# A change to a kernel

A Trainium2 kernel in raw Bass. Each change is traced through the code before it is run; then its result is given, and at the end why.

## The inputs

From the reference program:

~~~python
kernel_name = 'mk_adaln_d4_jaxref_r8_7a2975'
~~~

The reference program's inputs, by name, type and shape:

~~~text
L0_attn_x: float32 [8, 256, 128]
L0_attn_W_qkv: float32 [128, 384]
L0_attn_b_qkv: float32 [384]
L0_attn_W_out: float32 [128, 128]
L0_attn_b_out: float32 [128]
L0_ffn_norm1_w: float32 [128]
L0_ffn_norm2_w: float32 [128]
L0_ffn_Wq: float32 [128, 128]
L0_ffn_Wdkv: float32 [64, 128]
L0_ffn_Wuk: float32 [128, 64]
L0_ffn_Wuv: float32 [128, 64]
L0_ffn_Wo: float32 [128, 128]
L0_ffn_ln_g: float32 [64]
L0_ffn_ln_b: float32 [64]
L0_ffn_gate_w: float32 [4, 128]
L0_ffn_gate_b: float32 [4]
L0_ffn_W1: float32 [4, 512, 128]
L0_ffn_b1: float32 [4, 512]
L0_ffn_W2: float32 [4, 128, 512]
L0_ffn_b2: float32 [4, 128]
L0_c: float32 [8, 128]
L0_wmod: float32 [128, 768]
L1_attn_Wq: float32 [128, 128]
L1_attn_bq: float32 [128]
L1_attn_Wk: float32 [128, 128]
L1_attn_bk: float32 [128]
L1_attn_Wv: float32 [128, 128]
L1_attn_bv: float32 [128]
L1_attn_Wo: float32 [128, 128]
L1_attn_bo: float32 [128]
L1_attn_entropy_ema: float32 [16]
L1_attn_entropy_threshold: float32 [16]
L1_ffn_router_w: float32 [32, 128]
L1_ffn_router_bias: float32 [32]
L1_ffn_gate_w: float32 [32, 128, 128]
L1_ffn_up_w: float32 [32, 128, 128]
L1_ffn_down_w: float32 [32, 128, 128]
L1_ffn_sgate_w: float32 [512, 128]
L1_ffn_sup_w: float32 [512, 128]
L1_ffn_sdown_w: float32 [128, 512]
L1_c: float32 [8, 128]
L1_wmod: float32 [128, 768]
L2_attn_wq: float32 [128, 128]
L2_attn_bq: float32 [128]
L2_attn_wk: float32 [128, 128]
L2_attn_bk: float32 [128]
L2_attn_wv: float32 [128, 128]
L2_attn_bv: float32 [128]
L2_attn_wo: float32 [128, 128]
L2_attn_bo: float32 [128]
L2_ffn_proj: float32 [128, 16]
L2_ffn_C1: float32 [16, 64]
L2_ffn_Win1: float32 [129, 64]
L2_ffn_Wout1: float32 [512, 64]
L2_ffn_C2: float32 [16, 64]
L2_ffn_Win2: float32 [513, 64]
L2_ffn_Wout2: float32 [128, 64]
L2_c: float32 [8, 128]
L2_wmod: float32 [128, 768]
L3_attn_ln_gamma: float32 [128]
L3_attn_ln_beta: float32 [128]
L3_attn_w_qkv: float32 [128, 3072]
L3_attn_w_out: float32 [1024, 128]
L3_ffn_gate_w: float32 [1, 128, 8]
L3_ffn_experts: float32 [8, 128, 128]
L3_c: float32 [8, 128]
L3_wmod: float32 [128, 768]
~~~

## The kernel

This version passes the check below. Parts that the changes do not touch are left out, as marked.

~~~python
import numpy as np
from contextlib import ExitStack
import concourse.bass as bass
from concourse import mybir
F32 = mybir.dt.float32
BF16 = mybir.dt.bfloat16
F16 = mybir.dt.float16
I32 = mybir.dt.int32
U32 = mybir.dt.uint32
ALU = mybir.AluOpType
ACT = mybir.ActivationFunctionType
AX = mybir.AxisListType
P = 128
B, S, D = 8, 256, 128
# ... lines 15 to 24 left out
HD3 = 64
NG3 = H // 2
E0, C0 = 4, 4
E1, TOP1, SH1 = 32, 4, 4
EA = E1 + SH1
TILES1 = 96
PER_GROUP = 4
GROUPS1 = TILES1 // PER_GROUP
RING1 = 3
SHARED1 = SH1 * B // 2
PICKS1 = B * T * TOP1
DOWN_AT = 3 * D + 2 * E1 + 2 * EA * P
E2, R2, O2 = 16, 64, 4
E3 = 8
M3 = S // E3
ROUNDS3 = 8
LN_EPS, RMS_EPS = 1e-5, 1e-6
CLIP3 = 1e-6
MASKED = -1e30
SEARCH_LO = -2.0 ** -6
SEARCH_SPAN = 1.0 + 2.0 ** -5
# ... lines 46 to 52 stand in the diff
GROUP_WORDS = 4 * S // 2
QUADS = H // 4
QUICK_STEPS = 3
PSEUDO = 64.0
DAMPED = 0.85
# ... lines 58 to 64 stand in the diff
PASSES = {**dict.fromkeys(PHASES, B), "l1_ffn": PAIRS, "l2_ffn": PAIRS, "l3_ffn": 1, "l3_out": PAIRS}
ONCE = dict.fromkeys(PHASES, 1)
ATTN = [("wmod", 3 * D), ("wq", D), ("wk", D), ("wv", D), ("bq", 1), ("bk", 1),
        ("bv", D), ("wo", D), ("bo", D)]
ROPE = [("cosq", S), ("sinq", S), ("cosk", S), ("sink", S)]
COLUMNS = {
    "l0_attn": ATTN,
    "l0_ffn": [("wmod", 3 * D), ("n1", D), ("n2", D), ("wq", D), ("wqr", D), ("wdkv", 64),
               ("lng", 64), ("lnb", 64), ("wuk", D), ("wukr", D), ("wuv", D), ("wo", D),
               ("gate", E0), ("gateb", E0), ("w1", E0 * C0 * P), ("b1", E0 * C0), ("w2", E0 * C0 * D), ("b2", E0 * D)] + ROPE,
    "l1_attn": ATTN + [("ema", H), ("thr", H)],
    "l1_ffn": [("wmod", 3 * D), ("router", E1), ("routerb", E1), ("gate", EA * P), ("up", EA * P), ("down", EA * D)],
    "l2_attn": ATTN,
    "l2_ffn": [("wmod", 3 * D), ("proj", E2), ("c12", 2 * R2), ("win1", R2), ("win1b", 1),
               ("wout1", O2 * P), ("win2", O2 * P), ("win2b", 1), ("wout2", D)],
    "l3_attn": [("wmod", 3 * D), ("gamma", D), ("beta", D), ("wqk", NG3 * 4 * P), ("wv", H * HD3), ("wo", NG3 * D)] + ROPE,
    "l3_ffn": [("wmod", 3 * D), ("gate", E3), ("experts", E3 * D)],
}
CONSTS = [("ident", P),
          ("first", E0), ("order8", LEFT), ("karange", E2), ("kinv", E2), ("expert1", 1)]
def offsets(cols):
# ... lines 86 to 91 left out
    def __init__(self, sem, per, passes=PASSES, before=0):
        self.sem, self.per = sem, per
        self.base = {}
        total = before
        for ph in PHASES:
# ... lines 97 to 121 left out
ROUNDS = GROUP // COL_GROUPS
# ... lines 123 to 135 left out
    def __init__(self, sem, per, first=0):
        self.sem, self.per, self.first = sem, per, first
    def __call__(self, m, n):
        return (m - self.first) * self.per + n
def adaln_program(nc, x_in, c_in, const_in, ali_in, weights_in, out):
    ctx = ExitStack()
    with ctx:
# ... lines 143 to 163 left out
        def W(ph, name, rows=P):
# ... lines 165 to 207 left out
        big = sb("big", [P, ROWS1, S])
        small = [sb(f"small{i}", [P, T * E1]) for i in range(10)]
        hid = sb("hid", [P, 2, C0, T * P])
        keep, aim, low, mid, neg_mid, above, counts = (
            sb(n, [P, ROWS1]) for n in ("keep", "aim", "low", "mid", "neg_mid", "above", "counts"))
        mid_p = sb("mid_p", [P, ROWS1])
        start_half = sb("start_half", [P, ROWS1])
# ... lines 215 to 217 left out
        part, enough = (small[7][:, i * ROWS1:(i + 1) * ROWS1] for i in range(2))
        largest = small[8][:].rearrange("p (j e) -> p j e", e=LEFT)
        left, short = (small[9][:, i * ROWS1:(i + 1) * ROWS1] for i in range(2))
# ... lines 221 to 299 left out
        colsum = sb("colsum", [P, B, E3])
# ... lines 301 to 374 left out
        past = tail1[:, 6144:6400].rearrange("p (j e) -> p j e", e=LEFT)
        z_of, z_slope = tail1[:, 6400:6432], tail1[:, 6432:6464]
        same_head, in_head = tail1[:, 6464:6592], tail1[:, 6592:6608]
        gates1 = flat(probs[:])[:, 0:B * D]
        k_tokens = flat(probs[:])[:, 1024:1282].rearrange("p (t n) -> p t n", t=T)
        gram, k_sums = flat(probs[:])[:, 1282:1410], flat(probs[:])[:, 1410:1426]
        spread_q = nb[:].rearrange("p t d -> p (t d)")
        guesses = [flat(hb[:])[:, 64 * i:64 * (i + 1)].rearrange("p (u j) -> p u j", u=2) for i in range(3)]
        mean1, var1 = flat(hb[:])[:, 192:224], flat(hb[:])[:, 224:256]
        start_arg, start_step = neg_mid, mid
        sums_of = lambda b: colmax[:, ROWS1 * (b % 4):ROWS1 * (b % 4 + 1)].rearrange("p (h t) -> p h t", t=T)
        shift1, scale1 = (colsum[:].rearrange("p b e -> p (b e)")[:, i * B:(i + 1) * B] for i in range(2))
        tokens1 = O[:, 0, 0:T * D].rearrange("p (t d) -> p t d", t=T)
        kept_sum = O[:, 0, T * D:T * D + H * T].rearrange("p (t h) -> p t h", t=T)
        ones_at = lambda b: slice((HD + 1) * H * (b % 4), (HD + 1) * H * (b % 4 + 1))
        values_of = lambda b, t: V[:, t, ones_at(b)]
        minus_two = silu_b[:, 0:P // 2].bitcast(BF16)
        weighed_quad = V[:, 0, 576:576 + S]
        early_heads = 3 * H // 4
        weighed_at = ((slice(0, early_heads), pb[1][:, S:S + T * early_heads * (HD + 1)]),
                      (slice(early_heads, H), pb[1][:, 0:T * (H - early_heads) * (HD + 1)]))
        first_rows = front_n[:].rearrange("p t d -> p (t d)")
        tried_first = [first_rows[:, 64 * i:64 * (i + 1)].rearrange("p (u j) -> p u j", u=2) for i in range(2)]
        first_gain, first_base, first_side = (first_rows[:, 128 + ROWS1 * i:128 + ROWS1 * (i + 1)] for i in range(3))
# ... lines 399 to 405 stand in the diff
        keep_room = [gate_sign[:, H * i:H * (i + 1)] for i in range(5)]
        front_bank = lambda b: pb[0] if b else pb[6]
        guess_bank = lambda b: pb[5] if b else pb[6]
        feat_of = lambda b: next_feat[:] if b else front_n[:].rearrange("p t d -> p (t d)")
        every = dict.fromkeys(PHASES, 1)
        attn = ("l1_attn", "l3_attn")
        heads = dict.fromkeys(attn, H)
        n_turn = {"l1_attn": 1}
        pairs = {"l1_attn": H, "l3_attn": NG3}
        n_proj = {"l1_attn": 2, "l3_attn": 2 * NQ3}
        n_qkv = n_proj
        x_loaded, c_loaded, const_loaded, silu_done, masks_ready, stored = map(
            once, ("x_loaded", "c_loaded", "const_loaded", "silu_done", "masks_ready", "stored"))
        fixed_ready = once("fixed_ready")
        loaded = [once(f"weights_loaded_{ph}") for ph in WEIGHED]
        pass_done = signal("pass_done", **every)
        wide = ("l1_ffn", "l2_ffn", "l3_ffn")
        wide_step = once("wide_step")
        wide_silu = wide_signal("wide_silu", l1_ffn=1, l2_ffn=1)
        wide_mod = wide_signal("wide_mod", l1_ffn=2, l2_ffn=2, l3_ffn=1)
        n_wide_norm = {"l1_ffn": 3, "l2_ffn": 3, "l3_ffn": B}
# ... lines 427 to 446 left out
        probs_ready = signal("probs_ready", **heads)
# ... lines 448 to 498 left out
        keep_count = once("keep_count")
# ... lines 500 to 510 left out
        mid_ready = signal("mid_ready", l1_attn=QUICK_STEPS)
        counts_act = signal("counts_act", l1_attn=QUICK_STEPS)
# ... lines 513 to 527 left out
        sink_max, sink_next, sink_sum = map(once, ("sink_max", "sink_next", "sink_sum"))
        sink_step = keep_count
# ... lines 530 to 563 left out
        def stack_half(queue, u, sides):
            for i in sides:
                for slot, of in enumerate(SLOTS):
                    to = slice(64 * i + HD * slot, 64 * i + HD * slot + HD)
                    at = slice((2 * i + u) * HD * HALF, (2 * i + u + 1) * HD * HALF)
                    queue.dma_start(stack[to, u * HALF:(u + 1) * HALF], pair(at, *of)).then_inc(stacked[u].sem, 16)
        def expand_half(queue, m, u, sides=range(HPG)):
            for i in sides:
                for slot, of in enumerate(SLOTS):
                    to = slice(64 * i + HD * slot, 64 * i + HD * slot + HD)
                    at = slice((2 * i + u) * HD * HALF, (2 * i + u + 1) * HD * HALF)
# ... lines 575 to 591 left out
        def rows_of(h):
            return slice(64 * (h % 2), 64 * (h % 2) + STACK_ROWS), h // 2
# ... lines 594 to 609 left out
        def _(sp):
            sp.dma_start(x[:], x_in.rearrange("b (t p) d -> p (b t) d", p=P)).then_inc(x_loaded, 16)
            def load(i):
                n = DOWN_AT if WEIGHED[i] == "l1_ffn" else places[WEIGHED[i]][1]
                if WEIGHED[i] == "l0_ffn":
                    at, n_bias = places["l0_ffn"][0]["b2"]
                    end = at + n_bias
                    sp.dma_start(region[1][:, 0:at], weights_in["l0_ffn"][:, 0:at]).then_inc(loaded[i], 16)
                    sp.dma_start(region[1][:, end:n], weights_in["l0_ffn"][:, end:n]).then_inc(loaded[i], 16)
                    sp.dma_start(region[1][:, at:end], weights_in["l0_ffn"][0:1, at:end].to_broadcast([P, n_bias])).then_inc(loaded[i], 16)
# ... lines 620 to 702 left out
        def _(pool):
# ... lines 704 to 725 left out
            def wide_root(ph, g):
                (first, end), (_, _, var_w, rstd_w) = FRONT_GROUPS[g], front_room(ph)
                at = slice(T * first, T * end)
# ... lines 729 to 746 left out
            def early_root(b, ph="l3_ffn"):
                at = slice(T * b, T * b + T)
# ... lines 749 to 779 left out
            def link(ins):
                linked[0] += 1
                ins.then_inc(link_pool, 1)
                pool.wait_ge(link_pool, linked[0])
# ... lines 784 to 800 left out
            def split_qk(m):
                part = lambda r: pair_of(m, slice(0, P), r, r)
# ... lines 803 to 884 left out
                        front_root(1)
                        guess(0)
            def front_root(b, ph="l1_attn"):
                pool.wait_ge(front_var.sem, front_var(ph, b, 1))
                mean = moments[:, :, 0]
                link(nc.gpsimd.tensor_tensor(rstd[:], var[:], minus_half[:, 0:T], ALU.pow))
                link(nc.gpsimd.tensor_tensor(mean, mean, rstd[:], ALU.mult))
                nc.gpsimd.tensor_scalar(mean, mean, -1.0, None, ALU.mult).then_inc(front_rstd.sem, 1)
            def split_l1(b, ph="l1_attn"):
                part_of = lambda r: pair(slice(0, P), r, r)
                pool.wait_ge(qkv_ready.sem, qkv_ready(ph, b, 1))
                for half_in_place in stacked:
                    pool.wait_ge(half_in_place.sem, half_in_place(ph, b, 0))
                link(nc.gpsimd.tensor_copy(part_of(0), compact))
                link(nc.gpsimd.tensor_tensor(rest, compact, part_of(0), ALU.subtract))
                link(nc.gpsimd.tensor_copy(part_of(1), rest))
                nc.gpsimd.tensor_tensor(part_of(2), rest, part_of(1), ALU.subtract).then_inc(parts_ready.sem, 1)
                pool.wait_ge(parts_ready.sem, parts_ready(ph, b, 1))
            def quantiles():
                u, w, up, wp, ua, wa, power = (v[:, 0:H] for v in pows)
                spread_out = lambda v: v.rearrange("p (h t) -> p h t", t=T)
# ... lines 906 to 912 stand in the diff
                link(nc.gpsimd.tensor_tensor(wa, w, power, ALU.pow))
                link(nc.gpsimd.memset(power, TUKEY_B - 1.0))
                link(nc.gpsimd.tensor_tensor(up, u, power, ALU.pow))
                link(nc.gpsimd.tensor_tensor(wp, w, power, ALU.pow))
                link(nc.gpsimd.tensor_tensor(ua, ua, wa, ALU.subtract))
                link(nc.gpsimd.tensor_tensor(up, up, wp, ALU.add))
                link(nc.gpsimd.tensor_scalar(spread_out(z_of), all_tokens(ua), TUKEY_A, None, ALU.mult))
                link(nc.gpsimd.tensor_scalar(spread_out(z_slope), all_tokens(up), TUKEY_A * TUKEY_B * PSEUDO / S, None, ALU.mult))
            def guess(b, ph="l1_attn"):
                value, step = guesses[b % 3][:, 0, :], guesses[b % 3][:, 1, :]
                pool.wait_ge(guess_taken.sem, guess_taken(ph, b, 3))
                link(nc.gpsimd.tensor_tensor(var1, var1, start_half[:], ALU.pow))
                link(nc.gpsimd.tensor_tensor(step, var1, z_slope, ALU.mult))
                link(nc.gpsimd.tensor_tensor(value, var1, z_of, ALU.mult))
                nc.gpsimd.tensor_tensor(value, value, mean1, ALU.add).then_inc(guess_ready.sem, 1)
                pool.wait_ge(guess_ready.sem, guess_ready(ph, b, 1))
            def ask_start(b, ph="l1_attn"):
                pool.wait_ge(max_ready.sem, max_ready(ph, b, H))
                value = guesses[b % 3][:, 0, :]
                link(nc.gpsimd.tensor_tensor(start_arg[:], value, nmax[:].rearrange("p h t -> p (h t)"), ALU.add))
# ... lines 933 to 938 stand in the diff
                link(nc.gpsimd.tensor_tensor(first_gain, start_step[:], per_count, ALU.mult))
                link(nc.gpsimd.tensor_tensor(first_base, first_gain, aim_below, ALU.mult))
                nc.gpsimd.tensor_tensor(first_base, first_base, first, ALU.add).then_inc(ends_ready.sem, 1)
                pool.wait_ge(ends_ready.sem, ends_ready(ph, b, 1))
            def first_ends(b, ph="l1_attn"):
                at = b % 2
                pool.wait_ge(mid_ready.sem, mid_ready(ph, b, 1))
                first, below = tried_first[at][:, 0, :], tried_first[at][:, 1, :]
                link(nc.gpsimd.tensor_tensor(over[at][:, 0, :], first_side, start_step[:], ALU.mult))
                link(nc.gpsimd.tensor_tensor(over[at][:, 0, :], over[at][:, 0, :], first, ALU.add))
                link(nc.gpsimd.tensor_tensor(under[at][:, 0, :], over[at][:, 0, :], start_step[:], ALU.subtract))
                link(nc.gpsimd.tensor_tensor(under[at][:, 1, :], below, under_below, ALU.subtract))
                link(nc.gpsimd.tensor_tensor(under[at][:, 1, :], under[at][:, 1, :], first_side, ALU.mult))
                link(nc.gpsimd.tensor_tensor(under[at][:, 1, :], under[at][:, 1, :], under_below, ALU.add))
                link(nc.gpsimd.tensor_tensor(over[at][:, 1, :], over_below, below, ALU.subtract))
                link(nc.gpsimd.tensor_tensor(over[at][:, 1, :], over[at][:, 1, :], first_side, ALU.mult))
                nc.gpsimd.tensor_tensor(over[at][:, 1, :], over[at][:, 1, :], below, ALU.add).then_inc(ends_ready.sem, 1)
                pool.wait_ge(ends_ready.sem, ends_ready(ph, b, 2))
            def candidates(b, g, ph="l1_attn"):
                if g < CANDS:
                    pool.wait_ge(kept_ready.sem, kept_ready(ph, b, g // 2 + 1))
# ... lines 960 to 962 left out
                for two in (slice(0, 2), slice(2, 4)):
# ... lines 964 to 999 left out
            def l1_attn(ph="l1_attn"):
                split_l1(1)
                ask_start(0)
                for n in range(-1, B):
# ... lines 1004 to 1021 left out
                    if now(n + 1):
                        pool.wait_ge(mid_ready.sem, mid_ready(ph, n + 1, 2))
# ... lines 1024 to 1057 left out
        def _(pe):
# ... lines 1059 to 1113 left out
            def mask_diagonal(diagonal, hidden, n):
                w, groups = MASK_WIDTH, P // MASK_WIDTH
                for i in range(HPG):
                    for g in range(groups):
                        at, r = slice(w * g, w * g + w), (g + groups // HPG * i) % groups
                        of = slice(w * r, w * r + w)
# ... lines 1120 to 1450 left out
            def l1_scores(b, h, ph="l1_attn"):
                rows_h, g = slice(64 * (h % HPG), 64 * (h % HPG) + HD * len(SLOTS)), h // HPG
# ... lines 1453 to 1456 left out
                if n >= 3:
                    pe.wait_ge(probs_ready.sem, probs_ready(ph, b, h - 2))
# ... lines 1459 to 1462 left out
            def l1_turn_probs(b, h, ph="l1_attn"):
# ... lines 1464 to 1469 left out
                for t in range(T):
                    for k in range(T):
                        at = slice(t * S + k * P, t * S + (k + 1) * P)
                        keys = slice(k * P, (k + 1) * P)
# ... lines 1474 to 1476 left out
            def l1_weigh(b, h, ph="l1_attn"):
# ... lines 1478 to 1482 left out
                wide, part = HD + 1, slice(32 * (h % 4), 32 * (h % 4) + HD + 1)
# ... lines 1484 to 1624 left out
            def shared_rise(s, ph="l1_ffn"):
# ... lines 1626 to 1628 left out
                cols = slice((E1 + c) * P, (E1 + c + 1) * P)
# ... lines 1630 to 1799 left out
            def l3_scores(q, ph="l3_attn"):
                b, g = of3(q)
                pe.wait_ge(qkv_ready.sem, qkv_ready(ph, b, 2 * g + 2))
                if q:
                    pe.wait_ge(probs_ready.sem, probs_ready(ph, 0, 4 * q))
                for t in range(T):
                    for u in range(2):
                        for i in range(4):
                            of = slice(32 * i, 32 * (i + 1))
# ... lines 1809 to 1874 left out
            def l3_attn(ph="l3_attn"):
                for p in range(-1, N3 + 3):
# ... lines 1877 to 1893 left out
                    if p == N3:
                        pe.wait_ge(probs_ready.sem, probs_ready(ph, 0, 4 * N3))
# ... lines 1896 to 1992 left out
        def _(dve):
            V_ = nc.vector
            count = [0]
            def step(ins):
                count[0] += 1
                ins.then_inc(dve_step.sem, 1)
# ... lines 1999 to 2004 left out
            def front_step_of(ins):
                front_count[0] += 1
                ins.then_inc(front_step.sem, 1)
# ... lines 2008 to 2046 left out
            def front_end(ph, b):
                assert front_count[0] == FRONT_STEPS[ph], f"NSTEPS front {ph} {front_count[0]}"
            wide_count = [0]
            def wide_step_of(ins):
                wide_count[0] += 1
                ins.then_inc(wide_step, 1)
            def wide_settle():
                dve.wait_ge(wide_step, wide_count[0])
            def wide_stats_of(ph, g):
                (first, end), (stats_w, moments_w, var_w, _) = FRONT_GROUPS[g], front_room(ph)
                dve.wait_ge(pass_done.sem, pass_done(PHASES[PHASES.index(ph) - 1], end - 1, 2))
                for j in range(T * first, T * end):
# ... lines 2059 to 2061 left out
                for j in range(T * first, T * end):
                    wide_step_of(V_.bn_aggr(moments_w[:, j, :], stats_w[:, j, :]))
                wide_settle()
                at = slice(T * first, T * end)
                V_.tensor_scalar(var_w[:, at], moments_w[:, at, 1], LN_EPS, None, ALU.add).then_inc(wide_var_ready.sem, 1)
            def wide_norm_of(ph, g):
                (first, end), (_, moments_w, _, rstd_w) = FRONT_GROUPS[g], front_room(ph)
                dve.wait_ge(wide_rstd_ready.sem, wide_rstd_ready(ph, 0, g + 1))
                for j in range(T * first, T * end):
# ... lines 2071 to 2092 left out
            def each(row):
# ... lines 2094 to 2105 left out
            def split_step(ph, b, n):
# ... lines 2107 to 2110 left out
                part = pair(slice(0, P), n // 2, n // 2)
# ... lines 2112 to 2138 left out
            def link(ins):
                linked[0] += 1
                ins.then_inc(link_dve, 1)
# ... lines 2142 to 2167 left out
            def norm_ffn(m):
# ... lines 2169 to 2175 left out
                at = slice(m % B * D, (m % B + 1) * D)
# ... lines 2177 to 2240 left out
                link(V_.tensor_tensor(order, order, both(C("first")), ALU.mult))
# ... lines 2242 to 2351 left out
            def tokens_piped(m):
                dve.wait_ge(back_psum.sem, back_psum(m, 1))
                back = pb[7][:].rearrange("p (x c) -> p x c", c=PV_COLS)[:, :, 0:ROUNDS * (HD + 1)].rearrange("p x (i d) -> p x i d", d=HD + 1)
                each = rinv_n.rearrange("p (x i) -> p x i", i=ROUNDS)
                link(V_.reciprocal(each, back[:, :, :, HD]))
                linkup()
                for i in range(ROUNDS):
                    to = o_tokens.rearrange("p (x i a d) -> p x i a d", i=ROUNDS, a=COL_GROUPS, d=HD)[:, :, i]
                    of = back[:, :, i, 0:HD].rearrange("p (x a) d -> p x a d", a=COL_GROUPS)
                    by = each[:, :, i].rearrange("p (x a) -> p x a", a=COL_GROUPS)
# ... lines 2362 to 2462 left out
                            post_norm(m - 1)
                        if k == 5 and there(4) and is_ffn(m + 4):
                            norm_ffn(m + 4)
                    if m == 2 * B - 1 and ph == "l0_attn":
                        l1_stats(0)
                        l1_spread_silu()
                        l1_keep_counts()
                    if there(-1) and is_ffn(m - 1):
                        pick_expert(m - 1)
                        if m == 2 * B:
                            l1_stats(1)
                        for e in range(E0):
                            if e < 2:
                                add_bias(m - 1, 2 * e)
                                add_bias(m - 1, 2 * e + 1)
                            add_expert(m - 1, e)
                            if m == 2 * B and e < 3:
                                (l1_gram, l1_spread, l1_guess)[e](0)
                if ph == "l0_attn":
                    l1_take_values(0)
                    finish_ffn(2 * B - 1)
# ... lines 2484 to 2489 stand in the diff
                    dve.wait_ge(half_in_place.sem, half_in_place(2 * B, 0))
                n = [0]
                def then(ins):
                    n[0] += 1
                    ins.then_inc(keep_count, 1)
                    dve.wait_ge(keep_count, n[0])
                then(V_.memset(V[:, :, 0:4 * H * (HD + 1)], 1.0))
                then(V_.memset(k_tokens[:, :, P:P + 1], 1.0))
                for i in range(HPG):
                    then(V_.tensor_reduce(in_head.rearrange("p (u a i) -> p u a i", u=2, i=HPG)[:, :, :, i],
                                          C("ident").rearrange("p (i u d a) -> p i u a d", i=HPG, u=2, a=HALF)[:, i], AX.X, ALU.add))
                for i in range(HPG):
                    for u in range(2):
                        of = in_head.rearrange("p (u a i) -> p u a i", u=2, i=HPG)[:, u, :, i]
                        then(V_.tensor_copy(same_head.rearrange("p (i u d a) -> p i u d a", i=HPG, u=2, a=HALF)[:, i, u],
                                            of.unsqueeze(1).to_broadcast([P, HD, HALF])))
                dve.wait_ge(answered.sem, answered(ph, 0, 1))
                then(V_.tensor_scalar(e, e, 1.0, None, ALU.add))
                then(V_.reciprocal(q, e))
                then(V_.tensor_scalar(q, q, 0.9, 0.1, ALU.mult, ALU.add))
                then(V_.tensor_scalar(q, q, -1.0, 1.0, ALU.mult, ALU.add))
                then(V_.tensor_scalar(q, q, float(S), None, ALU.mult))
                then(V_.tensor_copy(keep_i[:], q))
                then(V_.tensor_copy(f, keep_i[:]))
                then(V_.tensor_tensor(kf, f, q, ALU.is_gt))
                then(V_.tensor_tensor(f, f, kf, ALU.subtract))
# ... lines 2516 to 2527 stand in the diff
                assert n[0] == KEEP_STEPS, f"KEEP {n[0]}"
            def bisect(ph, b):
                dve.wait_ge(probsT_psum.sem, probsT_psum(ph, b, 0))
                dve.wait_ge(cand_ready.sem, cand_ready(ph, b, CANDS))
                raised = [0]
                def then(ins, it):
                    raised[0] += 1
                    ins.then_inc(bisect_step.sem, 1)
                    dve.wait_ge(bisect_step.sem, bisect_step(ph, b, raised[0]) + it * BISECT_RAISES)
                link(V_.memset(low[:], SEARCH_LO))
                link(V_.memset(width[:], SEARCH_SPAN / 2))
                link(V_.memset(mid_p[:], SEARCH_LO + SEARCH_SPAN / 2))
                linkup()
                with dve.Fori(0, SEARCH_STEPS) as it:
                    for j in range(ROWS1):
                        last = V_.tensor_scalar(bisect_flags[j], row_of(b, j), mid_p[:, j:j + 1], 0.0, ALU.is_gt, ALU.add,
                                                accum_out=counts[:, j:j + 1])
                    then(last, it)
                    then(V_.tensor_tensor(above[:], counts[:], keep[:], ALU.is_ge), it)
                    then(V_.scalar_tensor_tensor(low[:], above[:], width[:, 0:1], low[:], ALU.mult, ALU.add), it)
                    then(V_.tensor_scalar(width[:], width[:], 0.5, None, ALU.mult), it)
                    then(V_.tensor_scalar(mid_p[:], low[:], width[:, 0:1], None, ALU.add), it)
                assert raised[0] == BISECT_RAISES, f"BISECT {raised[0]}"
# ... lines 2551 to 2556 left out
                for g in range(GROUPS):
# ... lines 2558 to 2564 left out
                    link(V_.tensor_tensor(counts[:, 4 * g:4 * g + 4], keep[:, 4 * g:4 * g + 4], counts[:, 4 * g:4 * g + 4], ALU.subtract))
# ... lines 2566 to 2622 left out
                dve.wait_ge(guess_taken.sem, guess_taken(ph, b, 2))
                by_row_of = lambda v: v.rearrange("p (h t) -> p t h", t=T)
                link(V_.tensor_tensor(part, mean1, mean1, ALU.mult))
                linkup()
                link(V_.scalar_tensor_tensor(by_row_of(var1), guess_bank(b)[:, S + 2 * H:S + 4 * H].rearrange("p (t h) -> p t h", t=T), 1.0 / S,
                                             by_row_of(part), ALU.mult, ALU.subtract))
                linkup()
                V_.tensor_scalar(var1, var1, 1e-12, None, ALU.max).then_inc(guess_taken.sem, 1)
            def l1_take_values(b, ph="l1_attn"):
                dve.wait_ge(proj_psum.sem, proj_psum(ph, b, 2))
                V_.tensor_tensor(V[:, :, ones_at(b)].rearrange("p t (h d) -> p t h d", h=H)[:, :, :, 0:HD],
                                 guess_bank(b)[:, 0:T * D].rearrange("p (t h d) -> p t h d", t=T, h=H),
                                 W(ph, "bv").rearrange("p (h d) -> p h d", h=H).unsqueeze(1).to_broadcast([P, T, H, HD]), ALU.add).then_inc(qkv_ready.sem, 1)
            def l1_max(b, h, ph="l1_attn"):
                n = b * H + h
                dve.wait_ge(scores_psum.sem, scores_psum(ph, b, h + 1))
                if b and h == 0:
                    dve.wait_ge(probs_ready.sem, probs_ready(ph, b - 1, H))
                    dve.wait_ge(start_asked.sem, start_asked(ph, b - 1, 1))
                V_.tensor_reduce(nmax[:, h, :], tiles(pb[2 + n % 3]), AX.X, ALU.max, negate=True).then_inc(max_ready.sem, 1)
            def count_below(b, it, ph="l1_attn"):
# ... lines 2644 to 2653 stand in the diff
                                          accum_out=at[:, 1, j:j + 1]))
            def first_move(b, ph="l1_attn"):
                dve.wait_ge(counts_act.sem, counts_act(ph, b, 1))
                dve.wait_ge(ends_ready.sem, ends_ready(ph, b, 1))
                linkup()
                link(V_.tensor_tensor(first_side, tried_first[b % 2][:, 1, :], keep_below, ALU.is_lt))
                link(V_.tensor_tensor(part, tried_first[b % 2][:, 1, :], first_gain, ALU.mult))
                linkup()
                V_.tensor_tensor(tried[b % 2][:, 0, :], first_base, part, ALU.subtract).then_inc(mid_ready.sem, 1)
            def narrow(b, it, ph="l1_attn"):
                at = b % 2
                dve.wait_ge(counts_act.sem, counts_act(ph, b, it + 1))
                if it == 1:
                    dve.wait_ge(ends_ready.sem, ends_ready(ph, b, 2))
                linkup()
                link(V_.tensor_tensor(enough, tried[at][:, 1, :], keep_below, ALU.is_lt))
                link(V_.tensor_tensor(short, tried[at][:, 1, :], keep_below, ALU.is_ge))
                linkup()
                link(V_.memset(gap[:], 0.0))
                two = [P, 2, ROWS1]
                link(V_.copy_predicated(under[at], enough.bitcast(I32).unsqueeze(1).to_broadcast(two), tried[at]))
                link(V_.copy_predicated(over[at], short.bitcast(I32).unsqueeze(1).to_broadcast(two), tried[at]))
                linkup()
            def between(b):
                at = b % 2
                link(V_.tensor_tensor(apart, over[at], under[at], ALU.subtract))
                link(V_.tensor_tensor(part, aim_below, under[at][:, 1, :], ALU.subtract))
# ... lines 2681 to 2688 left out
            def second_move(b, ph="l1_attn"):
                narrow(b, 1)
                between(b).then_inc(mid_ready.sem, 1)
            def settle_on(b, ph="l1_attn"):
                at = b % 2
                narrow(b, QUICK_STEPS - 1)
                link(between(b))
                link(V_.tensor_tensor(short, aim_below, over[at][:, 1, :], ALU.subtract))
# ... lines 2697 to 2699 left out
                link(V_.tensor_tensor(short, short, window_below, ALU.is_le))
                linkup()
                link(V_.memset(gap[:], 0.0))
                V_.copy_predicated(tried[at][:, 0, :], short.bitcast(I32), over[at][:, 0, :]).then_inc(mid_ready.sem, 1)
            def count_kept(b, first, end, ph="l1_attn"):
                at = b % 2
                if first == 0:
                    dve.wait_ge(mid_ready.sem, mid_ready(ph, b, QUICK_STEPS))
                    dve.wait_ge(cand_ready.sem, cand_ready(ph, b, 0))
                for j in range(first, end):
# ... lines 2710 to 2718 left out
            def doubt(b, ph="l1_attn"):
# ... lines 2720 to 2722 left out
                link(V_.scalar_tensor_tensor(left, tried[at][:, 1, :], -float(S), keep[:], ALU.add, ALU.add))
                linkup()
                link(V_.scalar_tensor_tensor(short, left, -float(LEFT), left, ALU.add, ALU.mult))
# ... lines 2726 to 2733 left out
            def settle_doubt(b, ph="l1_attn"):
                found = dve.value_load(doubts_i[:], min_val=0, max_val=P * ROWS1)
# ... lines 2736 to 2742 left out
                V_.tensor_tensor(past, C("order8").unsqueeze(1).to_broadcast([P, ROWS1, LEFT]),
                                 left.unsqueeze(2).to_broadcast([P, ROWS1, LEFT]), ALU.is_ge).then_inc(over_ready.sem, 1)
# ... lines 2745 to 2803 left out
            def l1_attn(ph="l1_attn"):
# ... lines 2805 to 2814 left out
                for n in range(-1, B):
# ... lines 2816 to 2864 left out
                    if now(n + 2):
                        l1_max(n + 2, 5)
                    if now(n):
                        mark(n, 4)
                        largest_of(n, 6)
                        mark(n, 5)
                    if now(n + 2):
                        l1_max(n + 2, 6)
                    if now(n + 3):
                        l1_gram(n + 3)
                    if now(n):
                        largest_of(n, 7)
                    if now(n + 2):
                        l1_max(n + 2, 7)
                        l1_max(n + 2, 8)
                    if now(n):
                        all_but_past(n, 6)
                    if now(n + 3):
                        l1_spread(n + 3)
                    if now(n):
                        mark(n, 6)
# ... lines 2886 to 2891 stand in the diff
                    if now(n + 1):
                        count_kept(n + 1, 0, 8)
                    if now(n + 2):
                        l1_max(n + 2, 11)
                        l1_max(n + 2, 12)
                    if now(n + 1):
                        count_kept(n + 1, 8, 16)
                    if now(n + 2):
                        l1_max(n + 2, 13)
                        l1_max(n + 2, 14)
                        l1_max(n + 2, 15)
                    if now(n + 1):
                        count_kept(n + 1, 16, 24)
                        count_kept(n + 1, 24, 32)
                    if now(n + 3):
                        l1_guess(n + 3)
                    if now(n + 1):
                        doubt(n + 1)
                wide_stats_of("l1_ffn", 0)
                wide_stats_of("l1_ffn", 1)
                wide_norm_of("l1_ffn", 0)
# ... lines 2913 to 2915 left out
            def l1_front(ph="l1_ffn"):
# ... lines 2917 to 2930 left out
                wide_step_of(V_.tensor_tensor(score, of_expert(pb[1][:]), each(W(ph, "routerb")), ALU.add))
# ... lines 2932 to 2937 left out
            def l1_route():
# ... lines 2939 to 2956 left out
                wide_step_of(V_.tensor_scalar(one, one, -1.0, float(TOP1), ALU.mult, ALU.add))
# ... lines 2958 to 2978 left out
            def l1_slots(ph="l1_ffn"):
# ... lines 2980 to 2998 left out
                wide_step_of(V_.tensor_scalar(tile_base, tile_base, float(P), 1.0, ALU.mult, ALU.add))
# ... lines 3000 to 3002 left out
                V_.tensor_scalar(expert_of_row, expert_of_row, float(E1 - 1), float(P), ALU.min, ALU.mult).then_inc(asked.sem, 1)
# ... lines 3004 to 3026 left out
                for q in range(4):
                    of_quarter = slice(q * quarter, (q + 1) * quarter)
                    in_half = slice(q % 2 * quarter, (q % 2 + 1) * quarter)
# ... lines 3030 to 3075 left out
            def combine(b, halves_of=(0, 1), ph="l1_ffn"):
                at = slice(T * b, T * (b + 1))
# ... lines 3078 to 3107 left out
            def end_pair(ph, p):
# ... lines 3109 to 3112 left out
                assert count[0] == DVE_STEPS[ph], f"NSTEPS main {ph} {count[0]}"
# ... lines 3114 to 3194 left out
            def l2_ranks(h, ph="l2_ffn"):
                for u in (2 * h, 2 * h + 1):
                    dve.wait_ge(answered.sem, answered(ph, 0, 5 + u + h))
                    dve.wait_ge(ranks_psum.sem, ranks_psum(ph, 0, (1 + u, 5 + u)[h]))
                    two = slice(2 * u, 2 * u + 2)
# ... lines 3200 to 3268 left out
            def l3_reciprocal(q, w, ph="l3_attn"):
                b, g = of3(q)
                at = 4 * g + 2 * w
                dve.wait_ge(probs_ready.sem, probs_ready(ph, b, at + 2))
# ... lines 3273 to 3291 left out
            def early_stats(b, ph="l3_ffn"):
                dve.wait_ge(pass_done.sem, pass_done("l3_attn", b, 2))
                at = slice(T * b, T * b + T)
# ... lines 3295 to 3347 left out
                    if there(p + 1):
                        l3_rope(p + 1, 1)
                    if ahead and g == 1:
                        l3_norm(ph, b + 1)
                        front_end(ph, b + 1)
                    if there(p):
                        l3_max(4 * p + 3)
                        l3_reciprocal(p, 0)
                    if b >= 1 and g == 2:
                        l3_end(b - 1)
                    if ahead and g == 0:
                        front_modulate(ph, b + 1)
                    if p == N3 + 1:
                        early_modulation()
                    if g == 3 and b + 2 < B:
                        front_row(ph, b + 2)
            def l3_ffn(ph="l3_ffn"):
                early_norm(B - 1)
                dve.wait_ge(wide_logits.sem, wide_logits(ph, 0, 1))
                V_.tensor_scalar(routes[:].rearrange("p t b e -> p b t e"), pb[1][:, 0:N16 * E3].rearrange("p (b t e) -> p b t e", b=B, t=T),
                                 CLIP3, None, ALU.max).then_inc(routes_ready, 1)
# ... lines 3369 to 3375 stand in the diff
                    dve.wait_ge(sink_step, n[0])
                over_t = lambda v: v.unsqueeze(1).to_broadcast([P, T, v.shape[1]])
                cols_of = lambda v, c: v[:, :, N_CHAIN3 * E3 * c:N_CHAIN3 * E3 * (c + 1)]
                cols = routes[:].rearrange("p t b e -> p t (b e)")
                rows = routes[:].rearrange("p t b e -> p (t b) e")
                cs = colsum[:].rearrange("p b e -> p (b e)")
                over_e = lambda v: v.unsqueeze(2).to_broadcast([P, T * B, E3])
                twice_of = twice.rearrange("p (t u n) -> p t u n", t=T, u=2)
                best_of = best[:].rearrange("p (t b) -> p t b", t=T).unsqueeze(3).to_broadcast([P, T, B, E3])
                dve.wait_ge(routes_ready, 1)
                dve.wait_ge(sink_max, 1)
                then(V_.tensor_tensor(cs, colmax[:, 0:B * E3], colmax[:, B * E3:], ALU.max))
                then(V_.reciprocal(colmax[:, 0:B * E3], cs))
                for c in range(CHAINS3):
                    V_.tensor_tensor(cols_of(cols, c), cols_of(cols, c), over_t(colmax[:, N_CHAIN3 * E3 * c:N_CHAIN3 * E3 * (c + 1)]), ALU.mult).then_inc(sink_next, 1)
                for r in range(ROUNDS3):
                    if r == 0:
                        then(V_.memset(single_room, MASKED))
                    if r == 1:
                        then(V_.memset(side_rank, -2.0 * E3))
                    if r == 2:
# ... lines 3397 to 3418 left out
                sides = (slice(0, R), slice(R, 2 * R))
# ... lines 3420 to 3437 left out
                then(V_.tensor_scalar(scaled_rank, gate, -float(E3), side_rank, ALU.mult, ALU.add))
# ... lines 3439 to 3507 left out
        def _(act):
# ... lines 3509 to 3646 left out
            def l1_exps(b, h, ph="l1_attn"):
# ... lines 3648 to 3654 left out
                last.then_inc(probs_ready.sem, 1)
# ... lines 3656 to 3665 left out
            def l1_take_normed(b, ph="l1_attn"):
                act.wait_ge(front_turned.sem, front_turned(ph, b, 1))
                if b:
                    act.wait_ge(proj_psum.sem, proj_psum(ph, b - 1, 2))
                else:
                    act.wait_ge(mod_taken, MODS[ph] + 1)
                nc.scalar.activation(feat_of(b), front_bank(b)[:, 0:S], ACT.Identity, bias=shift1[:, b:b + 1], scale=scale1[:, b:b + 1]).then_inc(front_feat.sem, 1)
            def l1_take_keys(b, ph="l1_attn"):
                act.wait_ge(guess_psum.sem, guess_psum(ph, b, 1))
                nc.scalar.activation(k_tokens[:, :, 0:P], tiles(guess_bank(b)[:, 0:T * P]), ACT.Copy).then_inc(keys_taken.sem, 1)
            def l1_take_out(b, ph="l1_attn"):
                act.wait_ge(turned.sem, turned(ph, b, 1))
                nc.scalar.activation(feat[:], pb[5][:, 0:T * P], ACT.Copy).then_inc(feat_ready.sem, 1)
            def l1_start(b, ph="l1_attn"):
                act.wait_ge(start_asked.sem, start_asked(ph, b, 1))
                nc.scalar.activation(tried_first[b % 2][:, 0, :], start_arg[:], ACT.Exp).then_inc(start_ready.sem, 1)
            signed = [0]
            def l1_count(b, it, first, end, ph="l1_attn"):
                at = (tried if it else tried_first)[b % 2]
                if it:
                    act.wait_ge(mid_ready.sem, mid_ready(ph, b, it))
# ... lines 3687 to 3693 stand in the diff
                    nc.scalar.activation(signs[signed[0] % len(signs)], row_of(b, j), ACT.Sign, bias=at[:, 0, j:j + 1], scale=-1.0,
                                         accum_out=at[:, 1, j:j + 1]).then_inc(sign_done, 1)
                if end == ROWS1:
                    act.wait_ge(sign_done, signed[0])
                    act.sem_inc(counts_act.sem, 1)
            def l1_take_probs(b, h, ph="l1_attn"):
                act.wait_ge(probsT_psum.sem, probsT_psum(ph, b, h + 1))
                if b * H + h >= 2:
                    act.wait_ge(pv_done.sem, pv_done(ph, b, h - 1))
                nc.scalar.activation(probsT[:, h % 2, :], pb[6 + h % 2][:], ACT.Relu).then_inc(probsT_ready.sem, 1)
            def l1_take_quad(b, q, ph="l1_attn"):
                act.wait_ge(pv_done.sem, pv_done(ph, b, 4 * q + 4))
                nc.scalar.activation(weighed_quad, pb[1][:, 0:S], ACT.Copy).then_inc(side_taken.sem, 1)
            def l1_attn(ph="l1_attn"):
                l1_take_normed(1)
                for h in range(H):
                    l1_exps(0, h)
                l1_take_keys(1)
                l1_start(0)
                l1_count(0, 0, ROWS_DVE, 20)
                for n in range(-1, B):
# ... lines 3715 to 3718 left out
                    if now(n + 1):
                        l1_count(n + 1, 0, 21, ROWS1)
# ... lines 3721 to 3728 left out
                    if now(n + 1):
                        l1_count(n + 1, 1, ROWS_DVE, 15)
# ... lines 3731 to 3742 left out
                    if now(n + 1):
                        l1_count(n + 1, 1, 28, ROWS1)
# ... lines 3745 to 3756 left out
                    if now(n + 1):
                        l1_count(n + 1, 2, ROWS_DVE, 16)
# ... lines 3759 to 3771 left out
                    if now(n + 1):
                        l1_count(n + 1, 2, 25, ROWS1)
# ... lines 3774 to 3793 left out
                    if now(n + 2):
                        l1_start(n + 2)
                        l1_count(n + 2, 0, ROWS_DVE, 10)
# ... lines 3797 to 3871 left out
            def l2_front(ph="l2_ffn"):
                wide_front(ph)
                for h in range(2):
                    at = slice(h * N16 // 2, (h + 1) * N16 // 2)
# ... lines 3876 to 3891 left out
            def l3_exps(h, ph="l3_attn"):
# ... lines 3893 to 3899 left out
                last.then_inc(probs_ready.sem, 1)
# ... lines 3901 to 3966 left out
def shape_constants():
    out = {"ident": np.eye(P)}
    row = np.arange(P)
    out["first"] = np.tile(np.arange(E0, 0, -1.0), (P, 1))
    out["order8"] = np.tile(np.arange(LEFT), (P, 1))
# ... lines 3972 to 4054 left out
    for i, ph in enumerate(WEIGHED):
# ... lines 4056 to 4062 left out
def side_by_side(cols, parts):
    at, n = offsets(cols)
    out = np.zeros((P, n), np.float32)
    for name, (first, width) in at.items():
        part = parts[name]
        assert part.shape[1] == width, (name, part.shape, width)
# ... lines 4069 to 4079 left out
    for ph in WEIGHED:
# ... lines 4081 to 4087 left out
~~~

## The check

Each version is built for the chip and then run in the instruction-level simulator with its race detector on. The run must end, and the outputs must be finite and agree with the reference within bounds. A version can fail by a data race, a semaphore race, a deadlock, NaN or inf, wrong values, a read of memory that it has not written, or a refusal by the build. The simulator fills memory that was never written with NaN and refuses most reads of bytes that still belong to an earlier tile.

## Change 1, to the kernel above

~~~diff
--- before.py
+++ after.py
@@ -46,7 +46,7 @@
 SEARCH_STEPS = 24
 LAST_STEP = SEARCH_SPAN * 2.0 ** -SEARCH_STEPS
 ROWS1 = H * T
-ROWS_DVE = 6
+ROWS_DVE, ROWS_FIRST = 6, 14
 GROUPS = ROWS1 // 4
 CANDS = 4
 BIT_GROUPS = GROUPS + 2
@@ -58,7 +58,7 @@
 TUKEY_A, TUKEY_B = 4.91, 0.14
 LEFT = 8
 BISECT_RAISES = 5
-KEEP_STEPS = 32
+KEEP_STEPS, RESPLIT_STEPS = 32, 10
 PHASES = ["l0_attn", "l0_ffn", "l1_attn", "l1_ffn", "l2_attn", "l2_ffn", "l3_attn", "l3_ffn", "l3_out"]
 WEIGHED = PHASES[:-1]
 PAIRS = B // 2
@@ -399,7 +399,8 @@
         routes_flat, masks_flat = (v[:].rearrange("p t b e -> p (t b e)") for v in (routes, masks3))
         keep_below, aim_below, under_below, over_below = (routes_flat[:, ROWS1 * i:ROWS1 * (i + 1)] for i in range(4))
         window_below, per_count = (masks_flat[:, ROWS1 * i:ROWS1 * (i + 1)] for i in range(2))
-        by_engine = ((slice(0, ROWS_DVE), 1.0), (slice(ROWS_DVE, ROWS1), 2.0))
+        rows_dve = lambda b: ROWS_DVE if b else ROWS_FIRST
+        by_engine = lambda b: ((slice(0, rows_dve(b)), 1.0), (slice(rows_dve(b), ROWS1), 2.0))
         silu1 = tail1[:, 0:B * P].rearrange("p (b n) -> p b n", b=B)
         mag1, two1 = (v.rearrange("p c n -> p (c n)") for v in cands[0:2])
         pows = [v[:, 32 * i:32 * (i + 1)] for v in (gate_b, next_gate_b) for i in range(4)][0:7]
@@ -906,7 +907,7 @@
                 all_tokens = lambda v: v.unsqueeze(2).to_broadcast([P, H, T])
                 link(nc.gpsimd.memset(power, TUKEY_B))
                 link(nc.gpsimd.memset(start_half[:], 0.5))
-                for of, each in by_engine:
+                for of, each in by_engine(0):
                     link(nc.gpsimd.memset(per_count[:, of], DAMPED / (PSEUDO * each)))
                 pool.wait_ge(keep_count, KEEP_STEPS)
                 link(nc.gpsimd.tensor_tensor(ua, u, power, ALU.pow))
@@ -933,6 +934,10 @@
                 nc.gpsimd.tensor_scalar(start_arg[:], start_arg[:], 0.0, None, ALU.min).then_inc(start_asked.sem, 1)
             def start_ends(b, ph="l1_attn"):
                 step = guesses[b % 3][:, 1, :]
+                if b == 1:
+                    for of, each in by_engine(b):
+                        link(nc.gpsimd.memset(per_count[:, of], DAMPED / (PSEUDO * each)))
+                    pool.wait_ge(keep_count, KEEP_STEPS + RESPLIT_STEPS)
                 pool.wait_ge(start_ready.sem, start_ready(ph, b, 1))
                 first = tried_first[b % 2][:, 0, :]
                 link(nc.gpsimd.tensor_tensor(start_step[:], first, step, ALU.mult))
@@ -2484,6 +2489,22 @@
             def l1_ask_sigmoid(ph="l1_attn"):
                 dve.wait_ge(loaded[2], 16)
                 V_.tensor_tensor(keep_room[0], W(ph, "ema"), W(ph, "thr"), ALU.subtract).then_inc(asked.sem, 1)
+            def split_rows(b, then):
+                for of, each in by_engine(b):
+                    then(V_.tensor_scalar(keep_below[:, of], keep[:, of], -each, float(S), ALU.mult, ALU.add))
+                    then(V_.tensor_scalar(aim_below[:, of], aim[:, of], -each, float(S), ALU.mult, ALU.add))
+                    then(V_.tensor_scalar(under_below[:, of], aim_below[:, of], -each * PSEUDO, None, ALU.add))
+                    then(V_.tensor_scalar(over_below[:, of], aim_below[:, of], each * PSEUDO, None, ALU.add))
+                    then(V_.memset(window_below[:, of], each * each * ((LEFT / 2) ** 2 + 0.3)))
+            def resplit_rows():
+                dve.wait_ge(mid_ready.sem, mid_ready("l1_attn", 0, QUICK_STEPS))
+                n = [KEEP_STEPS]
+                def then(ins):
+                    n[0] += 1
+                    ins.then_inc(keep_count, 1)
+                    dve.wait_ge(keep_count, n[0])
+                split_rows(1, then)
+                assert n[0] == KEEP_STEPS + RESPLIT_STEPS, f"RESPLIT {n[0]}"
             def l1_keep_counts(ph="l1_attn"):
                 z, e, q, f, kf = keep_room
                 for half_in_place in stack_in:
@@ -2516,12 +2537,7 @@
                 then(V_.tensor_scalar(f, f, 1.0, None, ALU.max))
                 then(V_.tensor_copy(keep[:].rearrange("p (h t) -> p h t", t=T), f.unsqueeze(2).to_broadcast([P, H, T])))
                 then(V_.tensor_scalar(aim[:], keep[:], -LEFT / 2, None, ALU.add))
-                for of, each in by_engine:
-                    then(V_.tensor_scalar(keep_below[:, of], keep[:, of], -each, float(S), ALU.mult, ALU.add))
-                    then(V_.tensor_scalar(aim_below[:, of], aim[:, of], -each, float(S), ALU.mult, ALU.add))
-                    then(V_.tensor_scalar(under_below[:, of], aim_below[:, of], -each * PSEUDO, None, ALU.add))
-                    then(V_.tensor_scalar(over_below[:, of], aim_below[:, of], each * PSEUDO, None, ALU.add))
-                    then(V_.memset(window_below[:, of], each * each * ((LEFT / 2) ** 2 + 0.3)))
+                split_rows(0, then)
                 aim_of = aim[:].rearrange("p (h t) -> p h t", t=T)[:, :, 0]
                 then(V_.tensor_scalar(pows[1][:, 0:H], aim_of, 1.0 / S, 0.5 / S, ALU.mult, ALU.max))
                 then(V_.tensor_scalar(pows[0][:, 0:H], pows[1][:, 0:H], -1.0, 1.0, ALU.mult, ALU.add))
@@ -2644,10 +2660,10 @@
                 at = (tried if it else tried_first)[b % 2]
                 if it == 0:
                     dve.wait_ge(start_ready.sem, start_ready(ph, b, 1))
-                    dve.wait_ge(probs_ready.sem, probs_ready(ph, b, (ROWS_DVE + 1) // 2))
+                    dve.wait_ge(probs_ready.sem, probs_ready(ph, b, (rows_dve(b) + 1) // 2))
                 else:
                     dve.wait_ge(mid_ready.sem, mid_ready(ph, b, it))
-                for j in range(ROWS_DVE):
+                for j in range(rows_dve(b)):
                     if j >= len(flags):
                         dve.wait_ge(link_dve, linked[0] + 1 - len(flags))
                     link(V_.tensor_scalar(flags[j % len(flags)], row_of(b, j), at[:, 0, j:j + 1], 0.0, ALU.is_le, ALU.add,
@@ -2886,6 +2902,8 @@
                         mark(n, 7)
                     if now(n + 1):
                         settle_on(n + 1)
+                    if n + 1 == 0:
+                        resplit_rows()
                     if now(n + 2):
                         l1_max(n + 2, 9)
                         l1_max(n + 2, 10)
@@ -3369,7 +3387,7 @@
                 wide_settle()
                 V_.memset(gap[:], 0.0).then_inc(pass_done.sem, 1)
             def l3_route():
-                n = [KEEP_STEPS]
+                n = [KEEP_STEPS + RESPLIT_STEPS]
                 def then(ins):
                     n[0] += 1
                     ins.then_inc(sink_step, 1)
@@ -3687,7 +3705,7 @@
                 else:
                     act.wait_ge(start_ready.sem, start_ready(ph, b, 1))
                     act.wait_ge(probs_ready.sem, probs_ready(ph, b, (end - 1) // T + 1))
-                for j in range(first, end):
+                for j in range(max(first, rows_dve(b)), end):
                     signed[0] += 1
                     if signed[0] > len(signs):
                         act.wait_ge(sign_done, signed[0] - len(signs))
~~~

### Trace

1. Hunks in order.
 - Constants: `ROWS_FIRST = 14` and `RESPLIT_STEPS = 10`.
 - `by_engine` becomes a function of `b`, through `rows_dve(b)`: 14 for b=0, otherwise 6.
 - Pool `quantiles` writes `per_count` with `by_engine(0)`.
 - Pool `start_ends` at b==1 rewrites `per_count` and waits on `keep_count` >= 42.
 - DVE gets `split_rows` and `resplit_rows`. They write `keep_below`, `aim_below`, `under_below`, `over_below`, `window_below`, and raise `keep_count`.
 - `l1_keep_counts` calls `split_rows(0, then)`.
 - `count_below` uses `rows_dve(b)` in its wait and its loop.
 - DVE `l1_attn` calls `resplit_rows()` after `settle_on(0)`.
 - `l3_route` starts its count at 42.
 - ACT `l1_count` starts at `max(first, rows_dve(b))`.

2. Step counts. `split_rows` makes five `then` calls for each of two slices, 10 in all. `l1_keep_counts` lost a loop of the same 10, so its assert at 32 holds. `resplit_rows` runs from 32 to 42 and its assert holds. `then` waits after every increment, so `under_below` and `over_below` are computed from a finished `aim_below`. This matters because the Trainium skill (Vector engine page) says the pipeline drain does not make a same-engine read-after-write safe.

3. Row coverage for b=0. DVE counts rows 0..13.
 - ACT pass 0: `l1_count(0, 0, ROWS_DVE, 20)` becomes 14..19, and the last printed piece, 21..31, is unchanged.
 - ACT pass 1: 6..14 becomes the single row 14, and 28..31 ends the pass.
 - ACT pass 2: 6..15 becomes 14, 15, and 25..31 ends the pass.
 - Pieces between the printed ones are left out. They pass through the same `max`, so no row below 14 can be counted there.
 - For b=1 the `max` gives 6, as before. `if end == ROWS1` still fires because `end` is not clipped, so `counts_act` gets its increment.

4. Are the DVE reads of the extra probabilities ready? Row 13 belongs to head 6, as T is 2. The wait is `probs_ready(ph, 0, (14 + 1) // 2)`, which asks for 7 heads, 0..6. For b>0 it asks for 3 heads, rows 0..5. `start_ready(0)` is also waited for, and ACT issues `l1_start(0)` after all sixteen `l1_exps(0, h)`, so the stronger wait adds no cycle.

5. Does the longer loop break the scratch `flags`? From j = len(flags) on, `dve.wait_ge(link_dve, linked[0] + 1 - len(flags))` waits for the earlier user of the slot. The list itself is left out, but the wrap is by modulo and guarded for any j. On ACT, `signed[0]` increases only for instructions emitted, so `sign_done` targets follow.

6. Do the numbers match the engine? DVE sums `is_le` and gives the number below; ACT sums sign(mid − p), which is twice that number minus S. `split_rows(0)` writes S − keep for columns 0..13 and S − 2·keep for 14..31. The offsets ±each·PSEUDO, the squared window and the `per_count` divisor all use the same `each`. The whole b=0 search is therefore consistent. `aim` and `keep` must still hold their values at the resplit; the printed writes are in `l1_keep_counts` only.

7. Can `resplit_rows` overwrite thresholds still being read for b=0? Pool reads `aim_below` in `start_ends(0)`, before its `ends_ready` step 1, and `under_below` and `over_below` in `first_ends(0)`, each linked before step 2. DVE waits for `ends_ready(ph, b, 2)` in `narrow(0, 1)`, well before the resplit. The DVE's own readers are in `narrow`, `between` and `settle_on`. The comparison with `window_below` is followed by `linkup()`, and `resplit_rows` waits for `mid_ready` step 3, raised by the final predicated copy. `QUICK_STEPS` is 3 and the steps come from `first_move`, `second_move` and `settle_on`, so the value is met exactly there. All readers are done.

8. Can a b=1 reader see the old split? `start_ends(1)` waits for 42 before it multiplies by `aim_below`. The later `first_ends(1)` follows on the same queue. DVE `first_move(1)` needs `ends_ready(ph, 1, 1)`, which comes after that wait. `count_below(1, 0)` itself reads no threshold. The new values reach every printed b=1 reader.

9. Is the `per_count` rewrite safe? Its printed reader is `link(nc.gpsimd.tensor_tensor(first_gain, start_step[:], per_count, ALU.mult))`, on Pool. The link waits for completion, so `start_ends(0)` has finished reading before the b=1 memsets, and each memset is linked before the next product. This meets the skill's GPSIMD warning that successive Pool instructions are not a barrier between cores. A left-out DVE line in `between` cannot be judged, but its b=0 uses would precede the `mid_ready` wait of the resplit.

10. Could the new Pool wait form a cycle? `start_ends(1)` needs `start_ready(1)`, hence ACT `l1_start(1)`, hence `start_asked(1)`, hence `pool.wait_ge(max_ready.sem, max_ready(ph, 1, H))`. That needs all sixteen `l1_max(1, h)`. In the n=-1 trip DVE issues `l1_max(n + 2, 9)` through 15 after `resplit_rows()`. Pool thus already had to pass a point behind the resplit, through `ask_start(1)`. The resplit waits only for DVE's own `mid_ready` and `keep_count`. No cycle arises, even with Pool work behind `start_ends(1)`.

11. Column reuse across batches: `tried_first[0][:, 1, 6:14]` is written by DVE at b=0 and by ACT at b=2. DVE finishes through `linkup()` in `first_move(0)` before raising `mid_ready`. ACT waits for that in `l1_count(0, 1, ...)`, long before b=2. Pool's read of `below` ends at `ends_ready` step 2, which DVE passes before `mid_ready` step 2, on which ACT waits for pass 2. `tried[0]` columns are read by `settle_on(0)` and later DVE work over all 32 columns, so their old ordering covers columns 6..13 too.

12. `keep_count` has a later user, `sink_step = keep_count`. `l3_route` now starts at 42, so its first wait asks for 43 and cannot be met by a resplit increment. The Pool wait for 32 in `quantiles` is met by DVE's 32nd increment alone; all printed increments come from DVE, in serial steps. Other uses of `sink_step` on left-out lines are not judged.

13. Operand legality: the added memsets and `tensor_scalar` operations are fp32 SBUF column slices starting at multiples of 4 bytes, of forms already present. No buffer is added. `routes` holds 128 columns for four 32-column tables, and the slices 0:14, 14:32, 0:6 and 6:32 stay inside them.

14. No printed line yields a fault. The riskiest new access is the overwrite of the threshold tables between batches 0 and 1. It is closed before by `dve.wait_ge(mid_ready.sem, mid_ready("l1_attn", 0, QUICK_STEPS))` and after by `pool.wait_ge(keep_count, KEEP_STEPS + RESPLIT_STEPS)`. The remaining risk is in left-out users of `aim`, the flag buffers or `sink_step`. The forecast is a pass.

Verdict before the run: it passes the check (chance of passing: 87 in 100).

### Result

The version passed the check.

## Why change 1 passed

A near version failed with a data race:

~~~text
RaceCondition: Single-core race (core 0)
READ(colsum) without proper synchronization with prior op WRITE(colsum) which is DVE instruction #3929, but this READ is only synchronized with DVE instructions through #3927.
Prior Instruction I-26359 : DVE TensorTensor wait:S[sink_max]>=1 out=[dt.float32@colsum_set:[[64, 128], [1, 64]]] in=[dt.float32@colmax_set:[[128, 128], [1, 64]], dt.float32@colmax_set+64:[[128, 128], [1, 64]]] op=AluOpType.max  update:S[keep_count]++1
Current Instruction I-26361 : DVE Reciprocal wait:S[keep_count]>=33 out=[dt.float32@colmax_set:[[128, 128], [1, 64]]] in=[dt.float32@colsum_set:[[64, 128], [1, 64]]]  update:S[keep_count]++1
~~~

From that version to this one:

~~~diff
--- before.py
+++ after.py
@@ -3388,5 +3388,5 @@
                 V_.memset(gap[:], 0.0).then_inc(pass_done.sem, 1)
             def l3_route():
-                n = [KEEP_STEPS]
+                n = [KEEP_STEPS + RESPLIT_STEPS]
                 def then(ins):
                     n[0] += 1
~~~

The riskiest place is the shared semaphore: `sink_step = keep_count`, so `l3_route` continues a count that `resplit_rows` has now raised by ten. `l1_keep_counts` ends at 32 and `resplit_rows` at 42, each held by its assert. The line that keeps `l3_route` right is `n = [KEEP_STEPS + RESPLIT_STEPS]`: its first `then` raises the semaphore to 43 and waits for 43, so the `reciprocal` that reads `cs` starts only after the maximum that writes it.

The near version kept `n = [KEEP_STEPS]`. Its first wait asked for 33, as the message shows: `wait:S[keep_count]>=33` on the `Reciprocal` I-26361. The semaphore stood at 42 before I-26359 was issued, so the wait was already met and did not cover that instruction's write of `colsum`. The message says the read is synchronized only through DVE #3927, while the write is #3929.

The rule is in the code (a cumulative semaphore wait must count every earlier increment) and in the Trainium skill's Vector engine page: the drain does not make a same-engine read-after-write safe. A stale read on the chip is possible there; not run.

The trace in hindsight. The forecast was right. Step 12 decided it: the start at 42 makes the first wait 43, which resplit increments cannot meet; the near version shows the race otherwise. Step 2 gives the counts behind it, 32 plus 10. Step 7's list of the DVE's own readers is incomplete: `first_move` reads `keep_below` too. Its conclusion stands, because `linkup()` follows that read before `first_move` raises `mid_ready`, ahead of the resplit on the same queue. Steps 3, 5, 9 and 12 rested partly on left-out lines: the middle `l1_count` pieces, the `flags` list, part of `between`, other uses of `sink_step`. Step 11 also took the old ordering of the `tried` columns to extend to columns 6..13 without quoting a wait. The pass settles these doubts for the simulated run only.

To carry over. When a change adds increments to a cumulative semaphore that a later phase reuses under another name, check that the later phase's starting count includes them; a low start turns its read-after-write waits into waits already met.
